# A change to a kernel

A Trainium2 kernel in raw Bass. Each change is traced through the code before it is run; then its result is given, and at the end why.

## The inputs

The reference program's inputs, by name, type and shape:

~~~text
x: float32 [8, 512, 256]
fside_16xSxS_0: float32 [16, 512, 512]
cond_64: float32 [8, 64]
mask_BxS_bk0: bool [8, 512]
L0_cond_g_in: float32 [256]
L0_cond_null_attn_bias: float32 [16]
L0_cond_Wq: float32 [256, 1024]
L0_cond_Wkv: float32 [256, 128]
L0_cond_Wo: float32 [1024, 256]
L0_cond_g_out: float32 [256]
L0_ffn_weight: float32 [256, 256]
L0_ffn_gate_w: float32 [8, 256]
L0_ffn_lora_U: float32 [8, 16, 256]
L0_ffn_lora_V: float32 [8, 256, 16]
~~~

## The kernel

This version passes the check below. Parts that the changes do not touch are left out, as marked.

~~~python
from contextlib import ExitStack
import concourse.bass as bass
from concourse import mybir
ALU = mybir.AluOpType
ACT = mybir.ActivationFunctionType
AX = mybir.AxisListType
F32 = mybir.dt.float32
BF16 = mybir.dt.bfloat16
U8 = mybir.dt.uint8
I32 = mybir.dt.int32
P = 128
B, N, D = 8, 512, 256
H, DH = 16, 64
INNER = H * DH
DC = D // P
MC = INNER // P
QT = N // P
E, R = 8, 16
EPS = 1e-5
SCALE = DH ** -0.5
FAR = 1e30
FW = D + E * R + E
PART = 4
class Layout:
    def __init__(self, late):
        self.late = late
        self.rounds = 1 if late else B
        self.preps = 2 if late else 1
        self.tiles = PART * self.preps
        self.nk = [P if late else P * (t + 1) for t in range(self.tiles)]
        self.k0 = [P * (t % PART) if late else 0 for t in range(self.tiles)]
        self.units = []
        for t in range(self.tiles):
            per = {P: 4, 2 * P: 2}.get(self.nk[t], 1)
            self.units += [(t, h, per) for h in range(0, H, per)]
        self.nu = len(self.units)
        self.first_side = 1 if late else 0
        self.sides = self.tiles + self.first_side
        self.batches = [[-1], [0, 1, 2, 3], [4, 5], [6, 7]] if late else [[0, 1, 2, 3]]
        self.last_unit = {(t, h // 8): u for u, (t, h, _) in enumerate(self.units)}
        self.side = {}
        u1 = {-1: -7, **{t: self.last_unit[t, 1] for t in range(self.tiles)}}
        for t in range(self.tiles):
            for hf in range(2):
                self.put(self.last_unit[t, hf], HALF_STAGES, t, hf)
        for t in range(-self.first_side, self.tiles):
            self.put(u1[t], TILE_STAGES, t, 0)
        self.pairs = []
        for k, batch in enumerate(self.batches):
            self.put(u1[batch[-1]], BATCH_STAGES, batch[-1], k)
            for m in range(0, len(batch), 2):
                self.put(u1[batch[-1]] + 2 * m, PAIR_STAGES, batch[-1], len(self.pairs))
                self.pairs.append((k, batch[m:m + 2]))
        self.steps = max(self.side) + 1
        self.order = [(n, x) for n in range(self.steps) for x in self.side.get(n, ())]
        self.x_uses = [x for _, x in self.order if x[0] in ("turn", "xtt", "tgt")]
        self.f_uses = [x for _, x in self.order if x[0] in ("ffn", "lora")]
    def put(self, start, stages, t, k):
        for lag, name in stages:
            pieces = self.side.setdefault(start + lag, [])
            pieces.append((name, t, k))
            pieces.sort(key=lambda x: (x[1], STAGE_ORDER.index(x[0]), x[2]))
    def at(self, n):
        return self.side.get(n, ())
HALF_STAGES = ((0, "delta"), (1, "p0"), (2, "den"), (4, "ctx"), (6, "turn"))
TILE_STAGES = ((7, "out"), (8, "out_end"), (9, "stat"), (10, "norm"), (11, "xtt"), (12, "ffn"), (13, "base"))
BATCH_STAGES = ((14, "gmax"), (15, "gexp"), (16, "gate"), (17, "tgt"))
PAIR_STAGES = ((18, "lora"), (19, "fin"))
STAGE_ORDER = [name for stages in (HALF_STAGES, TILE_STAGES, BATCH_STAGES, PAIR_STAGES) for _, name in stages]
def attention_ffn(nc, x_d, bias_d, cond_d, mask_d, g_in_d, nb_d, wq_d, wkv_d, wo_d, g_out_d,
                  w_d, gate_d, u_d, v_d, out_d):
    ctx = ExitStack()
    with ctx:
        def sb(name, shape, dt=F32):
            return ctx.enter_context(nc.sbuf_tensor(name, shape, dt))
        def bank(name):
            return ctx.enter_context(nc.psum_tensor(name, [P, 512], F32))
        def sem(name):
            return ctx.enter_context(nc.semaphore(name))
# ... lines 80 to 82 left out
        wkk = sb("wkk", [P, DC, P])
        wvn = sb("wvn", [P, DC, DH + H])
        wo = sb("wo", [P, MC, D])
        wcat = sb("wcat", [P, DC, FW])
        vcat = sb("vcat", [P, D])
        g_in = sb("g_in", [P, DC])
        g_out = sb("g_out", [P, DC])
        null_k = sb("null_k", [P, DH])
        null_v = sb("null_v", [P, DH])
        null_vt = sb("null_vt", [P, 1])
        null_ctx = sb("null_ctx", [P, P])
        null_bias = sb("null_bias", [P, H])
        y_null = sb("y_null", [P, D])
        pick = sb("pick", [P, P], BF16)
        mask_room = sb("mask_room", [P, B * N // 2])
        mask_far = mask_room[:, :].bitcast(BF16).rearrange("p (b n) -> p b n", b=B)
        mask_late = mask_room[:, 0:B * P].rearrange("p (b n) -> p b n", b=B)
        mask_row = sb("mask_row", [1, B, N], U8)
        xn_t = sb("xn_t", [P, DC, N])
        q_all = sb("q_all", [P, MC, N])
        kt_all = sb("kt_all", [P, 2, N])
        v_all = sb("v_all", [P, 2, PART, DH])
        ns_all = sb("ns_all", [P, 2, PART, H])
        probs = sb("probs", [P, 3, 512])
        xn = probs[:, 0:2, :].rearrange("p a (j d) -> p (a j) d", d=D)
        probs_t = sb("probs_t", [P, 2, 512])
        attn = sb("attn", [P, 2, 512])
        null_part = sb("null_part", [P, 2, 512])
        attn_t = sb("attn_t", [P, MC, P])
        xt = sb("xt", [P, D])
        xt_t = sb("xt_t", [P, DC, P])
        tg = sb("tg", [P, PART, E * R])
        tg_t = sb("tg_t", [P, PART, P])
# ... lines 116 to 118 left out
        rstd = sb("rstd", [P, 2 * PART])
        half = sb("half", [P, 2 * PART])
        neg_max = sb("neg_max", [P, 2, H])
        sums = sb("sums", [P, 2, H])
# ... lines 123 to 128 left out
        gate_s = sb("gate_s", [P, 2, PART, E])
        gate_1 = sb("gate_1", [P, 3, PART])
        big = sb("big", [P, H * P * (1 + 2 + 3 + 4)])
        starts = [0, H * P, 3 * H * P, 6 * H * P]
        bias_all = [big[:, s:s + H * P * (j + 1)].rearrange("p (h k) -> p h k", h=H)
                    for j, s in enumerate(starts)]
        o = [0]
        def carve(n):
            o[0] += n
            return big[:, o[0] - n:o[0]]
        bias_late = carve(H * P).rearrange("p (h k) -> p h k", h=H)
        q_late = carve(MC * N).rearrange("p (m n) -> p m n", m=MC)
        kt_late = carve(2 * N).rearrange("p (e n) -> p e n", e=2)
        xn_late = carve(PART * D).rearrange("p (j d) -> p j d", j=PART)
        lora_in_late = carve(PART * (FW - D)).rearrange("p (j n) -> p j n", j=PART)
        w_raw = carve(2 * D).rearrange("p (o d) -> p o d", o=2)
        u_raw = carve(D)
        gate_raw = carve(D)
        v_raw = carve(2 * E * R).rearrange("p (o n) -> p o n", o=2)
        wkv_raw = carve(DC * P).rearrange("p (c n) -> p c n", c=DC)
        wqk = carve(DC * INNER).rearrange("p (c h e) -> p c h e", c=DC, h=H)
        mask_late_raw = carve(B * P // 4).bitcast(U8).rearrange("p (b n) -> p b n", b=B)
        bias_masked = carve(2 * H * P).rearrange("p (t h k) -> p t h k", t=2, h=H)
        s_bank = [bank("s_bank0"), bank("s_bank1")]
        t_bank = bank("t_bank")
        c_bank = [bank("c_bank0"), bank("c_bank1")]
        x_bank = bank("x_bank")
        o_bank = bank("o_bank")
        f_bank = bank("f_bank")
        q_banks = s_bank + [t_bank, x_bank]
        xn_banks = [o_bank, f_bank]
        NAMES = """x_late_in0 x_late_in1 x_rest_in wq_in wkv_in small_in mask_in mask_late_in bias_masked_ready mask_zero g_in_in null_k_in bias_in bias_in0 bias_in1 bias_in2 bias_in3 wo_in ffn_in
            ident_zero ident_ready consts_ready wq_scaled wkk_ready wqk_ready null_q_ready bias_neg
            bias_ready mask_ready ffn_ps0 ffn_ps1 wcat_ready vcat_ps vcat_ready null_ctx_ready
            stats_done mv_done var_done rstd_done xn_done xnt_ps xnt_dve xnt_act k_ps kt_done v_ps v_done
            q_ps q_act q_dve s_ps scores_done exp_done t_ps probs_t_done pv_done
            delta_done p0_done den_done rden_done p0n_done null_part_done attn_mul_done attn_done
            x_ps x_read o_ps ostat_done omv_done ovar_done orstd_done xt_done
            f_ps f_read lora_in_done gmax_done gsub_done gexp_done gsum_done grec_done gate_done tg_done rest_done
            stored rest_stored wait_taken flag_max flag_ready""".split()
        s = {n: sem(n) for n in NAMES}
        def at(r, per, n):
            return r * per + n
        def held(eng, r):
            if not isinstance(r, int):
                eng.sem_inc(s["wait_taken"], 1)
        def q_of(p):
            return q_late if p else q_all
        def xn_of(L, t):
            return xn_late[:, t - PART, :] if t >= PART else xn[:, t, :]
        def lora_in_of(L, t0, n):
            if t0 >= PART:
                return lora_in_late[:, t0 - PART:t0 - PART + n, :]
            return lora_in[:, max(t0, 0):max(t0, 0) + n, :]
        def x_use(L, piece):
            return L.x_uses.index(piece)
        def f_use(L, piece):
            return L.f_uses.index(piece)
        def kt_of(p):
            return kt_late if p else kt_all
        block = ctx.enter_context(nc.Block())
        def sp_setup(eng):
            eng.dma_start(mask_row.rearrange("a b n -> a (b n)"),
                          mask_d.rearrange("(a b) n -> a (b n)", a=1)).then_inc(s["mask_in"], 16)
            for k in range(2):
                eng.dma_start(x_all[:, PART * k:PART * (k + 1), QT - 1, :],
                              x_d[PART * k:PART * (k + 1), (QT - 1) * P:, :].rearrange("b p d -> p b d")).then_inc(s[f"x_late_in{k}"], 16)
                if k == 0:
                    eng.dma_start(wkv_raw, wkv_d.rearrange("(c p) n -> p c n", c=DC)).then_inc(s["wkv_in"], 16)
                    eng.dma_start(wq[:, :, :], wq_d.rearrange("(c p) n -> p c n", c=DC)).then_inc(s["wq_in"], 16)
            eng.dma_start(bias_late, bias_d[:, (QT - 1) * P:, (QT - 1) * P:]
                          .rearrange("h p k -> p h k")).then_inc(s["bias_in"], 16)
            eng.dma_start(w_raw, w_d.rearrange("(o p) d -> p o d", p=P)).then_inc(s["ffn_in"], 16)
# ... lines 202 to 210 left out
        def act_setup_dma(eng):
            with nc.allow_non_contiguous_dma("gains and the null value, one word a partition"):
                eng.dma_start(g_in[:, :], g_in_d.rearrange("(c p) -> p c", c=DC)).then_inc(s["g_in_in"], 16)
                eng.dma_start(null_k[:, :], cond_d[0:1, :].to_broadcast((P, DH))).then_inc(s["null_k_in"], 16)
                eng.dma_start(mask_late_raw, mask_d[:, (QT - 1) * P:].unsqueeze(0).to_broadcast((P, B, P))).then_inc(s["mask_late_in"], 16)
                eng.dma_start(null_bias[:, :], nb_d.rearrange("(a h) -> a h", a=1).to_broadcast((P, H))).then_inc(s["small_in"], 16)
                eng.dma_start(null_v[:, :], cond_d[1:2, :].to_broadcast((P, DH))).then_inc(s["small_in"], 16)
                for e in range(2):
                    eng.dma_start(null_vt[e * DH:(e + 1) * DH, :], cond_d[1:2, :].rearrange("a p -> p a")).then_inc(s["small_in"], 16)
                eng.dma_start(g_out[:, :], g_out_d.rearrange("(c p) -> p c", c=DC)).then_inc(s["small_in"], 16)
        SMALL = 5 * 16
        def pool_setup(eng):
            g = nc.gpsimd
            g.memset(ident[:, :], 0.0).then_inc(s["ident_zero"], 1)
            eng.wait_ge(s["ident_zero"], 1)
            g.affine_select(out=ident[:, :], in_=ident[:, :], compare_op=ALU.not_equal, fill=1.0, base=0,
                            pattern=[[-1, P]], channel_multiplier=1).then_inc(s["ident_ready"], 1)
            g.memset(pick[:, :], 0.0)
            g.memset(half[:, :], -0.5)
            g.memset(kt_all[:, :, :], 0.0)
            g.memset(kt_late, 0.0).then_inc(s["consts_ready"], 1)
            eng.wait_ge(s["consts_ready"], 1)
            g.memset(pick[0:1, :], 1.0).then_inc(s["consts_ready"], 1)
        def pool_null_key(eng):
            g = nc.gpsimd
            eng.wait_ge(s["null_k_in"], 16)
            for c in range(DC):
                eng.wait_ge(s["wq_scaled"], c + 1)
                g.tensor_tensor(wqk[:, c, :, :], wq[:, c, :].rearrange("p (h e) -> p h e", h=H),
                                null_k[:, None, :].to_broadcast((P, H, DH)), ALU.mult).then_inc(s["wqk_ready"], 1)
            eng.wait_ge(s["bias_neg"], 1)
            g.affine_select(out=bias_late, in_=bias_late, compare_op=ALU.is_ge, fill=FAR, base=0,
                            pattern=[[0, H], [-1, P]], channel_multiplier=1).then_inc(s["bias_ready"], 1)
        def pool_general_bias(eng):
            for j in range(QT):
                eng.wait_ge(s["bias_neg"], 2 + j)
                own = bias_all[j][:, :, j * P:(j + 1) * P]
                nc.gpsimd.affine_select(out=own, in_=own, compare_op=ALU.is_ge, fill=FAR, base=0,
                                        pattern=[[0, H], [-1, P]], channel_multiplier=1).then_inc(s["bias_ready"], 1)
        def pool_rstd(eng, L, r, p):
            ts = slice(PART * p, PART * (p + 1))
            eng.wait_ge(s["var_done"], at(r, L.preps, p + 1))
            nc.gpsimd.tensor_tensor(rstd[:, ts], mv[:, ts, 1], half[:, ts], ALU.pow).then_inc(s["rstd_done"], 1)
        def pool_mask(eng, u):
            t, h0, per = LATE.units[u]
            if u >= 8:
                eng.wait_ge(s["scores_done"], u - 7)
            nc.gpsimd.tensor_tensor(bias_masked[:, t % 2, h0:h0 + per, :], bias_late[:, h0:h0 + per, :],
                                    mask_late[:, t:t + 1, :].to_broadcast((P, per, P)), ALU.add).then_inc(s["bias_masked_ready"], 1)
        def pool_late_start(eng):
            pool_rstd(eng, LATE, 0, 0)
            pool_rstd(eng, LATE, 0, 1)
            pool_null_key(eng)
            eng.wait_ge(s["bias_ready"], 1)
            eng.wait_ge(s["mask_ready"], 1)
            for u in range(4):
                pool_mask(eng, u)
        def pool_round(eng, L, r):
            g = nc.gpsimd
            if L.late:
                eng.wait_ge(s["small_in"], SMALL)
            for n in range(L.steps):
                for name, t, hf in L.at(n):
                    i = 2 * t + hf
                    if name == "den":
# ... lines 276 to 278 left out
                        g.tensor_tensor(null_part[:, hf, :].rearrange("p (h e) -> p h e", h=8),
                                        small[:, 3, hf, :].unsqueeze(2).to_broadcast((P, 8, DH)),
                                        null_v[:, None, :].to_broadcast((P, 8, DH)), ALU.mult).then_inc(s["null_part_done"], 1)
                    if name == "ctx":
                        eng.wait_ge(s["null_part_done"], at(r, 2 * L.tiles, i + 1))
                        eng.wait_ge(s["attn_mul_done"], at(r, 2 * L.tiles, i + 1))
                        g.tensor_tensor(attn[:, hf, :], attn[:, hf, :], null_part[:, hf, :], ALU.add).then_inc(s["attn_done"], 1)
                    if name == "stat":
                        k = t + L.first_side
                        eng.wait_ge(s["ovar_done"], at(r, L.sides, k + 1))
                        g.tensor_tensor(orstd[:, :], omv[:, 1:2], half[:, 0:1], ALU.pow).then_inc(s["orstd_done"], 1)
                if L.late and n + 4 < L.nu:
                    pool_mask(eng, n + 4)
        def dve_flag(eng):
            v = nc.vector
            words = mask_row.rearrange("a b n -> a (b n)").bitcast(I32).rearrange("a (b n) -> a b n", b=B)
            eng.wait_ge(s["mask_in"], 16)
            v.tensor_reduce(flag_f[0:1, :], words[:, :, 0:(QT - 1) * P // 4], axis=AX.XY, op=ALU.max).then_inc(s["flag_max"], 1)
            eng.wait_ge(s["flag_max"], 1)
            v.tensor_scalar(flag[0:1, :], flag_f[0:1, :], 1.0, None, ALU.min).then_inc(s["flag_ready"], 1)
        def dve_wkv(eng):
            v = nc.vector
            eng.wait_ge(s["g_in_in"], 16)
            eng.wait_ge(s["wkv_in"], 16)
            for c in range(DC):
                v.tensor_scalar(wkk[:, c, 0:DH], wkv_raw[:, c, 0:DH], g_in[:, c:c + 1], None, ALU.mult)
                v.tensor_scalar(wkk[:, c, DH:P], wkv_raw[:, c, 0:DH], g_in[:, c:c + 1], None, ALU.mult)
                last = v.tensor_scalar(wvn[:, c, 0:DH], wkv_raw[:, c, DH:P], g_in[:, c:c + 1], None, ALU.mult)
            last.then_inc(s["wkk_ready"], 1)
        def dve_wq(eng):
            eng.wait_ge(s["wq_in"], 16)
            for c in range(DC):
                nc.vector.tensor_scalar(wq[:, c, :], wq[:, c, :], g_in[:, c:c + 1], -SCALE, ALU.mult, ALU.mult).then_inc(s["wq_scaled"], 1)
        def dve_bias(eng):
            eng.wait_ge(s["bias_in"], 16)
            nc.vector.tensor_scalar(bias_late, bias_late, -1.0, None, ALU.mult).then_inc(s["bias_neg"], 1)
        def dve_mask_late(eng):
            eng.wait_ge(s["mask_late_in"], 16)
            nc.vector.tensor_scalar(mask_late, mask_late_raw, -FAR, FAR, ALU.mult, ALU.add).then_inc(s["mask_ready"], 1)
        def dve_null_q(eng):
            for c in range(DC):
                eng.wait_ge(s["wqk_ready"], c + 1)
                nc.vector.tensor_reduce(wvn[:, c, DH:DH + H], wqk[:, c, :, :], axis=AX.X, op=ALU.add).then_inc(s["null_q_ready"], 1)
        def dve_ffn(eng):
            v = nc.vector
            eng.wait_ge(s["small_in"], SMALL)
            v.tensor_copy(null_ctx[:, :], null_vt[:, 0:1].to_broadcast((P, P))).then_inc(s["null_ctx_ready"], 1)
            for c, bk in enumerate((o_bank, f_bank)):
                eng.wait_ge(s[f"ffn_ps{c}"], 1)
                v.tensor_scalar(wcat[:, c, :], bk[:, 0:FW], g_out[:, c:c + 1], None, ALU.mult).then_inc(s["wcat_ready"], 1)
            eng.wait_ge(s["vcat_ps"], 1)
            v.tensor_scalar(vcat[:, :], o_bank[:, 0:D], 1.0 / R, None, ALU.mult).then_inc(s["vcat_ready"], 1)
        def dve_general_setup(eng):
            v = nc.vector
            dve_wkv(eng)
            dve_wq(eng)
            dve_bias(eng)
            dve_null_q(eng)
            v.memset(mask_room[:, :], 0.0).then_inc(s["mask_zero"], 1)
            eng.wait_ge(s["mask_zero"], 1)
            v.tensor_scalar(mask_far[0:1, :, :], mask_row[:, :, :], -FAR, FAR, ALU.mult, ALU.add).then_inc(s["mask_ready"], 1)
            for k in range(2):
                eng.wait_ge(s[f"x_late_in{k}"], 16)
            eng.wait_ge(s["x_rest_in"], 16 * B)
        def dve_general_bias(eng):
            for j in range(QT):
                eng.wait_ge(s[f"bias_in{j}"], 16)
                nc.vector.tensor_scalar(bias_all[j], bias_all[j], -1.0, None, ALU.mult).then_inc(s["bias_neg"], 1)
# ... lines 347 to 360 left out
        def dve_norm(eng, L, r, p):
            v = nc.vector
            eng.wait_ge(s["rstd_done"], at(r, L.preps, p + 1))
            for t in range(PART * p, PART * (p + 1)):
                xin = x_all[:, t, QT - 1, :] if L.late else x_all[:, r, t, :]
                v.tensor_scalar(xn_of(L, t), xin, mv[:, t, 0:1], rstd[:, t:t + 1], ALU.subtract, ALU.mult).then_inc(s["xn_done"], 1)
        def dve_project(eng, L, r, p, between=()):
# ... lines 368 to 370 left out
            for m in range(1, MC, 2):
                eng.wait_ge(s["q_ps"], at(r, MC * L.preps, MC * p + m + 1))
                v.tensor_copy(q_of(p)[:, m, :], q_banks[m % 4][:, :]).then_inc(s["q_dve"], 1)
                if m // 2 < len(between):
                    between[m // 2](eng)
# ... lines 376 to 380 left out
        def dve_late_start(eng):
            dve_stats(eng, LATE, 0, 0)
            dve_wkv(eng)
            dve_norm(eng, LATE, 0, 0)
            dve_wq(eng)
            dve_stats(eng, LATE, 0, 1)
            dve_norm(eng, LATE, 0, 1)
            dve_project(eng, LATE, 0, 0, (dve_mask_late, dve_bias, nothing_for, lambda e: (dve_null_q(e), dve_ffn(e))))
            dve_project(eng, LATE, 0, 1)
        def dve_rest(eng, b):
            if b == 0:
                eng.wait_ge(s["f_read"], f_use(LATE, ("lora", -1, 0)) + 1)
                eng.wait_ge(s["x_rest_in"], 16 * B)
            part = x_all[:, b, 0:QT - 1, :]
            nc.vector.tensor_tensor(part, part, y_null[:, None, :].to_broadcast((P, QT - 1, D)),
                                    ALU.add).then_inc(s["rest_done"], 1)
        def dve_round(eng, L, r):
            v = nc.vector
            for n in range(L.steps):
                for name, t, hf in L.at(n):
# ... lines 401 to 405 left out
                    if name == "base":
# ... lines 407 to 409 left out
                        if t < 0:
                            v.tensor_copy(y_null[:, :], f_bank[:, 0:D]).then_inc(s["f_read"], 1)
                        else:
                            row = x_all[:, t, QT - 1, :] if L.late else x_all[:, r, t, :]
                            v.tensor_tensor(row, f_bank[:, 0:D], row, ALU.add).then_inc(s["f_read"], 1)
                    if name == "fin":
# ... lines 416 to 420 left out
                        if t0 < 0:
                            row = y_null[:, None, :]
                        else:
                            row = x_all[:, t0:t0 + nt, QT - 1, :] if L.late else x_all[:, r, t0:t0 + nt, :]
                        v.tensor_tensor(row, f_bank[:, 0:nt * D].rearrange("p (b d) -> p b d", b=nt), row, ALU.add).then_inc(s["f_read"], 1)
                if n < L.nu:
                    t, h0, per = L.units[n]
                    nk = L.nk[t]
                    if n >= 3:
                        eng.wait_ge(s["t_ps"], at(r, L.nu, n - 2))
                    if n == 0:
                        eng.wait_ge(s["v_done"], at(r, L.preps, L.preps))
                        if not L.late:
                            eng.wait_ge(s["bias_ready"], 1 + QT)
                    if L.late:
                        eng.wait_ge(s["bias_masked_ready"], n + 1)
                    eng.wait_ge(s["s_ps"], at(r, L.nu, n + 1))
                    held(eng, r)
                    for i in range(per):
                        h = h0 + i
                        bias = bias_masked[:, t % 2, h, :] if L.late else bias_all[t][:, h, :]
                        last = v.tensor_tensor_reduce(
                            out=probs[:, n % 3, i * nk:(i + 1) * nk], in0=s_bank[n % 2][:, i * nk:(i + 1) * nk],
                            in1=bias, scale=1.0, scalar=ns_all[:, t // PART, t % PART, h:h + 1], op0=ALU.add,
                            op1=ALU.min, accum_out=neg_max[:, t % 2, h:h + 1])
                    last.then_inc(s["scores_done"], 1)
                for name, t, hf in L.at(n):
                    i, k, piece = 2 * t + hf, t + L.first_side, (name, t, hf)
                    hs = slice(8 * hf, 8 * hf + 8)
                    if name == "delta":
                        eng.wait_ge(s["scores_done"], at(r, L.nu, L.last_unit[t, hf] + 1))
                        v.tensor_tensor(small[:, 0, hf, :], neg_max[:, t % 2, hs], ns_all[:, t // PART, t % PART, hs],
                                        ALU.subtract).then_inc(s["delta_done"], 1)
                    if name == "den":
                        eng.wait_ge(s["p0_done"], at(r, 2 * L.tiles, i + 1))
                        eng.wait_ge(s["exp_done"], at(r, L.nu, L.last_unit[t, hf] + 1))
                        v.tensor_tensor(small[:, 2, hf, :], small[:, 1, hf, :], sums[:, t % 2, hs], ALU.add).then_inc(s["den_done"], 1)
                        eng.wait_ge(s["den_done"], at(r, 2 * L.tiles, i + 1))
# ... lines 459 to 461 left out
                    if name == "ctx":
                        eng.wait_ge(s["pv_done"], at(r, L.nu, L.last_unit[t, hf] + 1))
                        if t:
                            eng.wait_ge(s["x_ps"], at(r, len(L.x_uses), x_use(L, ("turn", t - 1, hf)) + 1))
                        v.tensor_tensor(attn[:, hf, :].rearrange("p (h e) -> p h e", h=8),
                                        c_bank[hf][:, :].rearrange("p (h e) -> p h e", h=8),
                                        small[:, 4, hf, :].unsqueeze(2).to_broadcast((P, 8, DH)), ALU.mult).then_inc(s["attn_mul_done"], 1)
                    if name == "stat":
                        eng.wait_ge(s["o_ps"], at(r, L.sides, k + 1))
# ... lines 471 to 476 left out
                    if name in ("gmax", "gate"):
                        batch = L.batches[hf]
                        nt = len(batch)
                        lin = lora_in_of(L, batch[0], nt)
                        wide = gate_1[:, :, 0:nt].unsqueeze(3)
                    if name == "gmax":
                        eng.wait_ge(s["lora_in_done"], at(r, L.sides, L.first_side + batch[-1] + 1))
                        v.tensor_reduce(gate_1[:, 0, 0:nt], lin[:, :, E * R:], axis=AX.X, op=ALU.max).then_inc(s["gmax_done"], 1)
                        eng.wait_ge(s["gmax_done"], at(r, len(L.batches), hf + 1))
                        v.tensor_tensor(gate_s[:, 0, 0:nt, :], lin[:, :, E * R:], wide[:, 0].to_broadcast((P, nt, E)),
                                        ALU.subtract).then_inc(s["gsub_done"], 1)
                    if name == "gate":
# ... lines 489 to 492 left out
                        eng.wait_ge(s["grec_done"], at(r, len(L.batches), hf + 1))
                        v.tensor_tensor(gate_s[:, 0, 0:nt, :], gate_s[:, 1, 0:nt, :], wide[:, 2].to_broadcast((P, nt, E)),
                                        ALU.mult).then_inc(s["gate_done"], 1)
                        eng.wait_ge(s["gate_done"], at(r, len(L.batches), hf + 1))
                        for b in range(nt):
                            last = v.tensor_tensor(tg[:, b, :].rearrange("p (e q) -> p e q", e=E),
                                                   lin[:, b, 0:E * R].rearrange("p (e q) -> p e q", e=E),
                                                   gate_s[:, 0, b, :].unsqueeze(2).to_broadcast((P, E, R)), ALU.mult)
                        last.then_inc(s["tg_done"], 1)
                if L.late and 12 <= n < 12 + B:
                    dve_rest(eng, n - 12)
        def act_round(eng, L, r):
            a = nc.scalar
            for p in range(L.preps):
                eng.wait_ge(s["xnt_ps"], at(r, 2 * L.preps, 2 * p + 2))
                a.activation(xn_t[:, 1, :], xn_banks[1][:, :], ACT.Copy).then_inc(s["xnt_act"], 1)
                eng.wait_ge(s["k_ps"], at(r, L.preps, p + 1))
                a.activation(kt_of(p)[0:DH, 0, :], c_bank[0][0:DH, :], ACT.Copy)
                a.activation(kt_of(p)[DH:P, 1, :], c_bank[0][DH:P, :], ACT.Copy).then_inc(s["kt_done"], 1)
                for m in range(0, MC, 2):
                    eng.wait_ge(s["q_ps"], at(r, MC * L.preps, MC * p + m + 1))
                    a.activation(q_of(p)[:, m, :], q_banks[m % 4][:, :], ACT.Copy).then_inc(s["q_act"], 1)
            for n in range(L.steps):
                for piece in L.at(n - 1):
                    name, t, hf = piece
                    if name in ("turn", "xtt", "tgt"):
                        eng.wait_ge(s["x_ps"], at(r, len(L.x_uses), x_use(L, piece) + 1))
                        if name == "turn":
                            to, w = attn_t[:, 4 * hf:4 * hf + 4, :], 4
                        elif name == "xtt":
                            to, w = xt_t[:, :, :], DC
                        else:
                            w = len(L.batches[hf])
                            to = tg_t[:, 0:w, :]
                        a.activation(to, x_bank[:, 0:w * P].rearrange("p (m q) -> p m q", m=w), ACT.Copy).then_inc(s["x_read"], 1)
                if 2 <= n < L.nu + 2:
                    u = n - 2
                    w = L.units[u][2] * L.nk[L.units[u][0]]
                    if u >= 2:
                        eng.wait_ge(s["pv_done"], at(r, L.nu, u - 1))
                    eng.wait_ge(s["t_ps"], at(r, L.nu, u + 1))
                    a.activation(probs_t[:, u % 2, 0:w], t_bank[:, 0:w], ACT.Copy).then_inc(s["probs_t_done"], 1)
                if n < L.nu:
                    t, h0, per = L.units[n]
                    nk = L.nk[t]
                    eng.wait_ge(s["scores_done"], at(r, L.nu, n + 1))
                    for i in range(per):
                        h = h0 + i
                        slot = probs[:, n % 3, i * nk:(i + 1) * nk]
                        last = a.activation(slot, slot, ACT.Exp, bias=neg_max[:, t % 2, h:h + 1], scale=-1.0,
                                            accum_out=sums[:, t % 2, h:h + 1])
                    last.then_inc(s["exp_done"], 1)
                for name, t, hf in L.at(n):
                    i, k, piece = 2 * t + hf, t + L.first_side, (name, t, hf)
                    if name == "p0":
                        eng.wait_ge(s["delta_done"], at(r, 2 * L.tiles, i + 1))
                        a.activation(small[:, 1, hf, :], small[:, 0, hf, :], ACT.Exp).then_inc(s["p0_done"], 1)
                    if name == "gexp":
                        nt = len(L.batches[hf])
                        eng.wait_ge(s["gsub_done"], at(r, len(L.batches), hf + 1))
                        a.activation(gate_s[:, 1, 0:nt, :], gate_s[:, 0, 0:nt, :], ACT.Exp).then_inc(s["gexp_done"], 1)
        def pe_setup(eng):
            pe = nc.tensor
            eng.wait_ge(s["ffn_in"], 16 * 5)
            for c, bk in enumerate((o_bank, f_bank)):
                cols = slice(c * P, (c + 1) * P)
                for o2 in range(2):
                    pe.transpose(bk[:, o2 * P:(o2 + 1) * P], w_raw[:, o2, cols], ident[:, :])
                pe.transpose(bk[:, D:D + P], u_raw[:, cols], ident[:, :])
                pe.transpose(bk[:, D + P:FW], gate_raw[0:E, cols], ident[0:E, 0:E]).then_inc(s[f"ffn_ps{c}"], 1)
            eng.wait_ge(s["wcat_ready"], 1)
            pe.transpose(o_bank[:, 0:P], v_raw[:, 0, :], ident[:, :])
            pe.transpose(o_bank[:, P:D], v_raw[:, 1, :], ident[:, :]).then_inc(s["vcat_ps"], 1)
        def pe_project(eng, L, r, first):
            pe = nc.tensor
            if first:
                eng.wait_ge(s["ident_ready"], 1)
            for p in range(L.preps):
# ... lines 571 to 585 left out
                if p:
                    eng.wait_ge(s["kt_done"], at(r, L.preps, p))
                for c in range(DC):
                    last = pe.matmul(c_bank[0][:, :], wkk[:, c, :], xn_t[:, c, :], start=(c == 0), stop=(c == DC - 1))
                last.then_inc(s["k_ps"], 1)
                for m in range(MC):
                    if first and p == 0 and m == 0:
                        eng.wait_ge(s["wq_scaled"], DC)
                    if m >= 4 or p:
                        eng.wait_ge(s["q_dve" if m % 2 else "q_act"], at(r, 4 * L.preps, 4 * p + m // 2 - 1))
                    for c in range(DC):
                        last = pe.matmul(q_banks[m % 4][:, :], wq[:, c, m * P:(m + 1) * P], xn_t[:, c, :],
# ... lines 598 to 604 left out
                for j in range(PART):
                    for c in range(DC):
                        last = pe.matmul(c_bank[1][:, j * (DH + H):(j + 1) * (DH + H)], xn_t[:, c, j * P:(j + 1) * P],
                                         wvn[:, c, :], start=(c == 0), stop=(c == DC - 1))
                last.then_inc(s["v_ps"], 1)
        def pe_round(eng, L, r, first):
            pe = nc.tensor
            eng.wait_ge(s["q_act"], at(r, 4 * L.preps, 4 * L.preps))
            eng.wait_ge(s["q_dve"], at(r, 4 * L.preps, 4 * L.preps))
            eng.wait_ge(s["kt_done"], at(r, L.preps, L.preps))
            eng.wait_ge(s["v_done"], at(r, L.preps, L.preps))
            if first:
                if not L.late:
                    eng.wait_ge(s["mask_ready"], 1)
                eng.wait_ge(s["consts_ready"], 2)
                eng.wait_ge(s["null_ctx_ready"], 1)
                eng.wait_ge(s["vcat_ready"], 1)
                eng.wait_ge(s["wcat_ready"], 2)
                eng.wait_ge(s["wo_in"], 16)
            def free_x(piece):
                if x_use(L, piece):
                    eng.wait_ge(s["x_read"], at(r, len(L.x_uses), x_use(L, piece)))
            def free_f(piece):
                if f_use(L, piece):
                    eng.wait_ge(s["f_read"], at(r, len(L.f_uses), f_use(L, piece)))
            for n in range(L.steps):
                if n < L.nu:
                    t, h0, per = L.units[n]
                    nk, k0, p, j = L.nk[t], L.k0[t], t // PART, t % PART
                    bk = s_bank[n % 2]
                    if n >= 2:
                        eng.wait_ge(s["scores_done"], at(r, L.nu, n - 1))
                    if not L.late:
                        pe.matmul(bk[:, 0:per * nk], pick[:, :], mask_far[:, r, 0:nk].unsqueeze(1).to_broadcast((P, per, nk)),
                                  start=True, stop=False)
                    if per == 1:
                        last = pe.matmul(bk[:, 0:nk], q_of(p)[:, h0 // 2, j * P:(j + 1) * P],
                                         kt_of(p)[:, h0 % 2, k0:k0 + nk], start=False, stop=True)
                    else:
                        for i in range(0, per, 2):
                            last = pe.matmul(bk[:, i * nk:(i + 2) * nk].rearrange("p (e k) -> p e k", e=2),
                                             q_of(p)[:, (h0 + i) // 2, j * P:(j + 1) * P],
                                             kt_of(p)[:, :, k0:k0 + nk], start=L.late, stop=(L.late or i == per - 2))
                    last.then_inc(s["s_ps"], 1)
                if 2 <= n < L.nu + 2:
                    u = n - 2
                    t, h0, per = L.units[u]
                    if u >= 1:
                        eng.wait_ge(s["probs_t_done"], at(r, L.nu, u))
                    eng.wait_ge(s["exp_done"], at(r, L.nu, u + 1))
                    for i in range(per * L.nk[t] // P):
                        last = pe.transpose(t_bank[:, i * P:(i + 1) * P], probs[:, u % 3, i * P:(i + 1) * P], ident[:, :])
                    last.then_inc(s["t_ps"], 1)
                if 3 <= n < L.nu + 3:
                    u = n - 3
                    t, h0, per = L.units[u]
                    nb = L.nk[t] // P
                    if h0 % 8 == 0 and t:
                        eng.wait_ge(s["attn_mul_done"], at(r, 2 * L.tiles, 2 * (t - 1) + h0 // 8 + 1))
                    eng.wait_ge(s["probs_t_done"], at(r, L.nu, u + 1))
                    for i in range(per):
                        h = h0 + i
                        for kb in range(nb):
                            last = pe.matmul(c_bank[h // 8][:, (h % 8) * DH:(h % 8 + 1) * DH],
                                             probs_t[:, u % 2, (i * nb + kb) * P:(i * nb + kb + 1) * P],
                                             v_all[:, t // PART, L.k0[t] // P + kb, :], start=(kb == 0), stop=(kb == nb - 1))
                    last.then_inc(s["pv_done"], 1)
                for name, t, hf in L.at(n):
                    i, k, piece = 2 * t + hf, t + L.first_side, (name, t, hf)
                    if name == "turn":
                        free_x(piece)
                        eng.wait_ge(s["attn_done"], at(r, 2 * L.tiles, i + 1))
                        for m in range(4):
                            last = pe.transpose(x_bank[:, m * P:(m + 1) * P], attn[:, hf, m * P:(m + 1) * P], ident[:, :])
                        last.then_inc(s["x_ps"], 1)
                    if name in ("out", "out_end"):
                        if t >= 0:
                            eng.wait_ge(s["x_read"], at(r, len(L.x_uses), x_use(L, ("turn", t, name == "out_end")) + 1))
                        if name == "out" and k:
                            eng.wait_ge(s["xt_done"], at(r, L.sides, k))
                        for m in range(4) if name == "out" else range(4, MC):
                            last = pe.matmul(o_bank[:, 0:D], null_ctx[:, :] if t < 0 else attn_t[:, m, :], wo[:, m, :],
                                             start=(m == 0), stop=(m == MC - 1))
                        if name == "out_end":
                            last.then_inc(s["o_ps"], 1)
                    if name == "xtt":
                        free_x(piece)
                        eng.wait_ge(s["xt_done"], at(r, L.sides, k + 1))
                        for c in range(DC):
                            last = pe.transpose(x_bank[:, c * P:(c + 1) * P], xt[:, c * P:(c + 1) * P], ident[:, :])
                        last.then_inc(s["x_ps"], 1)
                    if name == "ffn":
# ... lines 697 to 715 left out
        LATE, ALL = Layout(True), Layout(False)
        def sp_general_bias(eng):
            eng.wait_ge(s["bias_ready"], 1)
            eng.wait_ge(s["vcat_ready"], 1)
            eng.wait_ge(s["null_q_ready"], DC)
            eng.wait_ge(s["mask_late_in"], 16)
            eng.wait_ge(s["consts_ready"], 2)
            for j in range(QT):
                eng.dma_start(bias_all[j], bias_d[:, j * P:(j + 1) * P, 0:(j + 1) * P]
                              .rearrange("h p k -> p h k")).then_inc(s[f"bias_in{j}"], 16)
        def sp_round(eng, L, r):
# ... lines 727 to 731 left out
            for name, t, hf in L.f_uses:
# ... lines 733 to 739 left out
                else:
                    rows = out_d[bass.ds(r, 1), t0 * P:(t0 + nt) * P, :]
                    eng.dma_start(rows.rearrange("a (t p) d -> p (a t) d", p=P),
                                  x_all[:, r, t0:t0 + nt, :]).then_inc(s["stored"], 16)
        def paths(eng, late, general, body, finish=lambda L: None):
            eng.wait_ge(s["flag_ready"], 1)
            early = eng.value_load(flag[0:1, 0:1], min_val=0, max_val=1)
# ... lines 747 to 756 left out
        def nothing():
            pass
        def nothing_for(eng):
            pass
        @block.sync
        def _(sp):
            sp_setup(sp)
            paths(sp, nothing, lambda: sp_general_bias(sp), lambda L, r, first: sp_round(sp, L, r),
                  lambda L: sp.wait_ge(s["stored"], 16 * (B + B // 2 if L.late else B * QT // 2)))
        @block.gpsimd
        def _(pool):
            pool_setup(pool)
            paths(pool, lambda: pool_late_start(pool), lambda: pool_null_key(pool),
                  lambda L, r, first: (
                      None if L.late else (pool_rstd(pool, L, r, 0), pool_general_bias(pool) if first else None),
                      pool_round(pool, L, r)))
        @block.scalar
        def _(act):
            act_setup_dma(act)
            paths(act, nothing, nothing, lambda L, r, first: act_round(act, L, r))
        @block.vector
        def _(dve):
            dve_flag(dve)
            paths(dve, lambda: dve_late_start(dve), lambda: dve_general_setup(dve), lambda L, r, first: (
                None if L.late else (dve_stats(dve, L, r, 0), dve_norm(dve, L, r, 0),
                                     dve_project(dve, L, r, 0, (nothing_for, nothing_for, nothing_for, dve_ffn) if first else ()),
                                     dve_general_bias(dve) if first else None),
                dve_round(dve, L, r)))
        @block.tensor
        def _(pe):
            paths(pe, nothing, nothing, lambda L, r, first: (
                pe_project(pe, L, r, first), pe_round(pe, L, r, first)))
_INS = ["x", "fside_16xSxS_0", "cond_64", "mask_BxS_bk0", "L0_cond_g_in", "L0_cond_null_attn_bias", "L0_cond_Wq",
        "L0_cond_Wkv", "L0_cond_Wo", "L0_cond_g_out", "L0_ffn_weight", "L0_ffn_gate_w", "L0_ffn_lora_U",
        "L0_ffn_lora_V"]
def kernel(**inputs):
# ... lines 793 to 798 left out
    for name in _INS:
        a = np.ascontiguousarray(inputs[name])
        arrays[f"in_{name}"] = a
        args.append(nc.dram_tensor(f"in_{name}", a.shape, mb.dt.from_np(a.dtype), kind="ExternalInput").ap())
    args.append(nc.dram_tensor("out", (B, N, D), mb.dt.float32, kind="ExternalOutput").ap())
# ... lines 804 to 807 left out
~~~

## The check

Each version is built for the chip and then run in the instruction-level simulator with its race detector on. The run must end, and the outputs must be finite and agree with the reference within bounds. A version can fail by a data race, a semaphore race, a deadlock, NaN or inf, wrong values, a read of memory that it has not written, or a refusal by the build. The simulator fills memory that was never written with NaN and refuses most reads of bytes that still belong to an earlier tile.

## Change 1, to the kernel above

~~~diff
--- before.py
+++ after.py
@@ -32,7 +32,7 @@
         self.units = []
         for t in range(self.tiles):
             per = {P: 4, 2 * P: 2}.get(self.nk[t], 1)
-            self.units += [(t, h, per) for h in range(0, H, per)]
+            self.units += [(t, h + e, per) for h in range(0, H, 2 * per) for e in range(2)]
         self.nu = len(self.units)
         self.first_side = 1 if late else 0
         self.sides = self.tiles + self.first_side
@@ -100,7 +100,7 @@
         mask_row = sb("mask_row", [1, B, N], U8)
         xn_t = sb("xn_t", [P, DC, N])
         q_all = sb("q_all", [P, MC, N])
-        kt_all = sb("kt_all", [P, 2, N])
+        kt_all = sb("kt_all", [P, N])
         v_all = sb("v_all", [P, 2, PART, DH])
         ns_all = sb("ns_all", [P, 2, PART, H])
         probs = sb("probs", [P, 3, 512])
@@ -138,7 +138,7 @@
             return big[:, o[0] - n:o[0]]
         bias_late = carve(H * P).rearrange("p (h k) -> p h k", h=H)
         q_late = carve(MC * N).rearrange("p (m n) -> p m n", m=MC)
-        kt_late = carve(2 * N).rearrange("p (e n) -> p e n", e=2)
+        kt_late = carve(N)
         xn_late = carve(PART * D).rearrange("p (j d) -> p j d", j=PART)
         lora_in_late = carve(PART * (FW - D)).rearrange("p (j n) -> p j n", j=PART)
         w_raw = carve(2 * D).rearrange("p (o d) -> p o d", o=2)
@@ -226,9 +226,7 @@
             g.affine_select(out=ident[:, :], in_=ident[:, :], compare_op=ALU.not_equal, fill=1.0, base=0,
                             pattern=[[-1, P]], channel_multiplier=1).then_inc(s["ident_ready"], 1)
             g.memset(pick[:, :], 0.0)
-            g.memset(half[:, :], -0.5)
-            g.memset(kt_all[:, :, :], 0.0)
-            g.memset(kt_late, 0.0).then_inc(s["consts_ready"], 1)
+            g.memset(half[:, :], -0.5).then_inc(s["consts_ready"], 1)
             eng.wait_ge(s["consts_ready"], 1)
             g.memset(pick[0:1, :], 1.0).then_inc(s["consts_ready"], 1)
         def pool_null_key(eng):
@@ -255,7 +253,7 @@
             t, h0, per = LATE.units[u]
             if u >= 8:
                 eng.wait_ge(s["scores_done"], u - 7)
-            nc.gpsimd.tensor_tensor(bias_masked[:, t % 2, h0:h0 + per, :], bias_late[:, h0:h0 + per, :],
+            nc.gpsimd.tensor_tensor(bias_masked[:, t % 2, h0:h0 + 2 * per - 1:2, :], bias_late[:, h0:h0 + 2 * per - 1:2, :],
                                     mask_late[:, t:t + 1, :].to_broadcast((P, per, P)), ALU.add).then_inc(s["bias_masked_ready"], 1)
         def pool_late_start(eng):
             pool_rstd(eng, LATE, 0, 0)
@@ -434,10 +432,10 @@
                             eng.wait_ge(s["bias_ready"], 1 + QT)
                     if L.late:
                         eng.wait_ge(s["bias_masked_ready"], n + 1)
-                    eng.wait_ge(s["s_ps"], at(r, L.nu, n + 1))
+                    eng.wait_ge(s["s_ps"], at(r, L.nu // 2, n // 2 + 1))
                     held(eng, r)
                     for i in range(per):
-                        h = h0 + i
+                        h = h0 + 2 * i
                         bias = bias_masked[:, t % 2, h, :] if L.late else bias_all[t][:, h, :]
                         last = v.tensor_tensor_reduce(
                             out=probs[:, n % 3, i * nk:(i + 1) * nk], in0=s_bank[n % 2][:, i * nk:(i + 1) * nk],
@@ -507,8 +505,7 @@
                 eng.wait_ge(s["xnt_ps"], at(r, 2 * L.preps, 2 * p + 2))
                 a.activation(xn_t[:, 1, :], xn_banks[1][:, :], ACT.Copy).then_inc(s["xnt_act"], 1)
                 eng.wait_ge(s["k_ps"], at(r, L.preps, p + 1))
-                a.activation(kt_of(p)[0:DH, 0, :], c_bank[0][0:DH, :], ACT.Copy)
-                a.activation(kt_of(p)[DH:P, 1, :], c_bank[0][DH:P, :], ACT.Copy).then_inc(s["kt_done"], 1)
+                a.activation(kt_of(p)[:, :], c_bank[0][:, :], ACT.Copy).then_inc(s["kt_done"], 1)
                 for m in range(0, MC, 2):
                     eng.wait_ge(s["q_ps"], at(r, MC * L.preps, MC * p + m + 1))
                     a.activation(q_of(p)[:, m, :], q_banks[m % 4][:, :], ACT.Copy).then_inc(s["q_act"], 1)
@@ -537,7 +534,7 @@
                     nk = L.nk[t]
                     eng.wait_ge(s["scores_done"], at(r, L.nu, n + 1))
                     for i in range(per):
-                        h = h0 + i
+                        h = h0 + 2 * i
                         slot = probs[:, n % 3, i * nk:(i + 1) * nk]
                         last = a.activation(slot, slot, ACT.Exp, bias=neg_max[:, t % 2, h:h + 1], scale=-1.0,
                                             accum_out=sums[:, t % 2, h:h + 1])
@@ -628,23 +625,20 @@
                 if f_use(L, piece):
                     eng.wait_ge(s["f_read"], at(r, len(L.f_uses), f_use(L, piece)))
             for n in range(L.steps):
-                if n < L.nu:
+                if n < L.nu and n % 2 == 0:
                     t, h0, per = L.units[n]
                     nk, k0, p, j = L.nk[t], L.k0[t], t // PART, t % PART
-                    bk = s_bank[n % 2]
-                    if n >= 2:
-                        eng.wait_ge(s["scores_done"], at(r, L.nu, n - 1))
+                    if n:
+                        eng.wait_ge(s["scores_done"], at(r, L.nu, n))
                     if not L.late:
-                        pe.matmul(bk[:, 0:per * nk], pick[:, :], mask_far[:, r, 0:nk].unsqueeze(1).to_broadcast((P, per, nk)),
-                                  start=True, stop=False)
-                    if per == 1:
-                        last = pe.matmul(bk[:, 0:nk], q_of(p)[:, h0 // 2, j * P:(j + 1) * P],
-                                         kt_of(p)[:, h0 % 2, k0:k0 + nk], start=False, stop=True)
-                    else:
-                        for i in range(0, per, 2):
-                            last = pe.matmul(bk[:, i * nk:(i + 2) * nk].rearrange("p (e k) -> p e k", e=2),
-                                             q_of(p)[:, (h0 + i) // 2, j * P:(j + 1) * P],
-                                             kt_of(p)[:, :, k0:k0 + nk], start=L.late, stop=(L.late or i == per - 2))
+                        for e in range(2):
+                            pe.matmul(s_bank[e][:, 0:per * nk], pick[:, :],
+                                      mask_far[:, r, 0:nk].unsqueeze(1).to_broadcast((P, per, nk)), start=True, stop=False)
+                    for i in range(per):
+                        for e in range(2):
+                            rows = slice(DH * e, DH * (e + 1))
+                            last = pe.matmul(s_bank[e][:, i * nk:(i + 1) * nk], q_of(p)[rows, h0 // 2 + i, j * P:(j + 1) * P],
+                                             kt_of(p)[rows, k0:k0 + nk], start=L.late, stop=(L.late or i == per - 1))
                     last.then_inc(s["s_ps"], 1)
                 if 2 <= n < L.nu + 2:
                     u = n - 2
@@ -663,7 +657,7 @@
                         eng.wait_ge(s["attn_mul_done"], at(r, 2 * L.tiles, 2 * (t - 1) + h0 // 8 + 1))
                     eng.wait_ge(s["probs_t_done"], at(r, L.nu, u + 1))
                     for i in range(per):
-                        h = h0 + i
+                        h = h0 + 2 * i
                         for kb in range(nb):
                             last = pe.matmul(c_bank[h // 8][:, (h % 8) * DH:(h % 8 + 1) * DH],
                                              probs_t[:, u % 2, (i * nb + kb) * P:(i * nb + kb + 1) * P],
~~~

### Trace

1. Hunks in order.
- `units`: each pair of units now covers one group of `2*per` heads, even heads then odd heads.
- `kt_all` goes from `[P, 2, N]` to `[P, N]`, and `kt_late` from `carve(2 * N)` to `carve(N)`. Later carves of `big` move down 512 words.
- `pool_setup`: the two key memsets go, and the first `consts_ready` increment moves to the `half` memset.
- `pool_mask`: head slices get step 2.
- DVE scores: `s_ps` wait becomes `at(r, L.nu // 2, n // 2 + 1)`, and `h = h0 + 2 * i`.
- ACT: one full key copy replaces two half copies, and exp uses `h0 + 2 * i`.
- PE: scores for units n and n+1 are issued at even n into both `s_bank`s, with 64-row operands. The `scores_done` wait becomes n.
- PE value product: `h = h0 + 2 * i`.

2. Does the unit list still cover each head once? Late, per=4: `range(0, 16, 8)` gives (t,0), (t,1), (t,8), (t,9). The heads are 0,2,4,6 / 1,3,5,7 / 8,10,12,14 / 9,11,13,15. General, nk=256, per=2: h0 = 0,1,4,5,8,9,12,13, with heads 0,2 / 1,3 and so on up to 12,14 / 13,15. With per=1, h0 runs 0..15. The counts are 32 late and 4+8+16+16 = 44 general, both unchanged. Every tile starts at an even unit (0, 4, 12, 28 in general), so a pair never crosses tiles.

3. Do the halves still end where the side stages expect? `last_unit[t, h // 8]` keeps the last u. Late tile 0 gives half 0 → 1 and half 1 → 3. Unit 1 holds the odd heads of 0..7, so at its end all of 0..7 are done. `delta`, `den` and `ctx` read contiguous slices of 8 after that unit. The schedule of side stages is therefore the same.

4. Heads against the score operands. PE at even n reads `q_of(p)[rows, h0 // 2 + i, ...]`. For n=0 the indices are 0..3; for n=2, h0=8, they are 4..7. A chunk m of q holds head 2m in rows 0:64 and 2m+1 in rows 64:128 (INNER columns m*P..). Bank e column block i receives head h0+2i+e. DVE unit n reads `s_bank[n % 2]` with h = (h0+e)+2i. General last pair, n=42: h0=14, chunk 7, heads 14 and 15. All match.

5. Are key rows 64:128 a copy of the keys? `dve_wkv` writes `wkk[:, c, 0:DH]` and `wkk[:, c, DH:P]` from the same `wkv_raw[:, c, 0:DH]`, so `c_bank[0]` holds K in both halves. `a.activation(kt_of(p)[:, :], c_bank[0][:, :], ...)` writes all 128×512 elements. No part of either key buffer needs the removed zeros, because each matmul contracts only its own 64 rows. `pe_round` waits `kt_done` for all preps before reading. No NaN can enter here.

6. Operand legality. Both score operands start at partition 0 or 64, 64 rows each. The Trainium skill's TensorE page allows start partitions 0/32/64/96, row position following the SBUF operands. Output is 128 partitions of fp32, at most 512 columns: 4*128, 2*256, 384, 512. It fits one bank.

7. Can two row tiles meet in one bank? The Trainium skill's PSUM page warns that TensorE writes from different row tiles of one tiling mode into one bank and quadrant collide. Here rows 0:64 always go to `s_bank[0]` and rows 64:128 always to `s_bank[1]`. In the general path `pick` uses all 128 rows, so it shares row groups with each later half, and PE matmuls start and complete in program order. This is the new access closest to a rule, and the bank index `s_bank[e]` keeps the two half tiles apart.

8. Accumulate bits. Late: each matmul has `start=True` and owns its columns; clearing bits leaves the data of earlier blocks, and nothing adds to them. General: the mask matmul with `start=True` covers 0:per*nk in each bank, then `start=False` adds once per block. For per=1, i=0 closes the group. The interleave of banks opens no second group in either.

9. Bank reuse. At n=2 PE waits `scores_done` ≥ 2, so units 0 and 1 are read. At n=30 late it waits 30. Both banks are free of DVE reads before either is rewritten. At n=0, `q_act` and `q_dve` full counts clear the projection's readers.

10. `s_ps` counts. PE increments once per pair, on the last e=1 matmul; matmuls complete in order, so bank 0 is covered too. DVE at n=0 and n=1 waits 1, at n=30 and 31 waits 16 = nu//2. General n=43 waits 22, and the next round starts at 22+1. PE is the only printed incrementer. `held` still runs once a unit, so its count is unchanged; `paths` is left out in part.

11. Does the stronger PE wait close a cycle? PE step n now needs DVE scores of unit n-1. These need `t_ps` ≥ n-3, set at PE step n-2, and the `s_ps` of the previous pair, from PE step n-2. They need `bias_masked_ready` ≥ n, from Pool step n-5, which waits scores n-8 (u-7 with u = n-1). DVE side work of step ≤ n-2 needs PE results as follows: `ctx` needs `pv_done` from one step earlier and, for t above 0, the `x_ps` of the previous tile's `turn`, also from an earlier step, and `stat` needs `o_ps` one step earlier. `den` needs `p0_done` from ACT one step earlier, whose probs copy needs PE of that same earlier step. Printed stages before the scores at n-1 depend on earlier PE steps by lag (12→13, 18→19); their waits are left out. Nothing reaches PE step n. No cycle.

12. Value product guard: `if h0 % 8 == 0 and t` still fires at the first unit of each half (h0 0 and 8), since odd-head units follow. `h // 8` for h=7 is 0 and for 15 is 1. `c_bank` reuse stays guarded.

13. `pool_mask` slices: h0=9 gives `9:16:2` → 9,11,13,15, four heads, in bounds; h0=0 gives `0:7:2`. Both slices step along the free dimension, with dim 0 untouched. Reuse at u≥8: unit u-8 has the same heads and `t % 2`, and the wait `u - 7` covers its read.

14. `pool_setup`: is the second `pick` write ordered after the first? Each Q7 core runs its share in order, and `consts_ready` ≥ 1 comes on the `half` memset, which every core completes after its `pick` share. The total is still 2, as `pe_round` and `sp_general_bias` wait. With `kt_late` no longer memset, no write of it can trail into the general bias.

15. Carve shift. All carves share the running offset, so none overlap, and the total falls by 512 words. `sp_general_bias` waits for all users before overwriting the whole of `big`, independent of offsets. `mask_late_raw` keeps a word-aligned start.

16. Weighing. No fault was found. The riskiest new access is the pair of 64-row matmuls issued side by side, closed by `s_bank[e]` and by the wait `at(r, L.nu, n)`. Remaining doubt lies in how the full-row mask matmul before a half-row one is treated. A pass is the likely result.

Verdict before the run: it passes the check (chance of passing: 86 in 100).

### Result

The version passed the check.

## Why change 1 passed

A near version failed with a data race:

~~~text
PsumBankConflict: PSUM bank conflict (core 0): DVE READ(s_bank0) and the earlier PE WRITE(s_bank0) both use PSUM bank 0, partitions 0-31, and nothing orders them: the earlier instruction is PE instruction #89 and engine DVE is only synchronized with PE instructions through #82.
Prior Instruction I-3489 :  PE Matmult out=[dt.float32@s_bank0_set+384:[[512, 128], [1, 128]]] in=[dt.float32@kt_all_set:[[512, 64], [1, 128]], dt.float32@q_all_set+1536:[[4096, 64], [1, 128]]] start_tensor_calc=True stop_tensor_calc=True tile_size=(64, 128) tile_position=(0, 0) 
[cut]
~~~

From that version to this one (the hunks that bear on the fault; 3 others are left out):

~~~diff
--- before.py
+++ after.py
@@ -33,5 +33,5 @@
         for t in range(self.tiles):
             per = {P: 4, 2 * P: 2}.get(self.nk[t], 1)
-            self.units += [(t, h, per) for h in range(0, H, per)]
+            self.units += [(t, h + e, per) for h in range(0, H, 2 * per) for e in range(2)]
         self.nu = len(self.units)
         self.first_side = 1 if late else 0
@@ -181,9 +181,4 @@
                 return lora_in_late[:, t0 - PART:t0 - PART + n, :]
             return lora_in[:, max(t0, 0):max(t0, 0) + n, :]
-        def scores_of(L, n, h, heads):
-            t, h0, per = L.units[n]
-            nk = L.nk[t]
-            start = 0 if per == 1 else (n % 2) * 256 + (h - h0) // 2 * nk
-            return s_bank[h % 2][:, start:start + heads * nk]
         def x_use(L, piece):
             return L.x_uses.index(piece)
@@ -438,11 +433,11 @@
                     if L.late:
                         eng.wait_ge(s["bias_masked_ready"], n + 1)
-                    eng.wait_ge(s["s_ps"], at(r, L.nu, n + 1))
+                    eng.wait_ge(s["s_ps"], at(r, L.nu // 2, n // 2 + 1))
                     held(eng, r)
                     for i in range(per):
-                        h = h0 + i
+                        h = h0 + 2 * i
                         bias = bias_masked[:, t % 2, h, :] if L.late else bias_all[t][:, h, :]
                         last = v.tensor_tensor_reduce(
-                            out=probs[:, n % 3, i * nk:(i + 1) * nk], in0=scores_of(L, n, h, 1),
+                            out=probs[:, n % 3, i * nk:(i + 1) * nk], in0=s_bank[n % 2][:, i * nk:(i + 1) * nk],
                             in1=bias, scale=1.0, scalar=ns_all[:, t // PART, t % PART, h:h + 1], op0=ALU.add,
                             op1=ALU.min, accum_out=neg_max[:, t % 2, h:h + 1])
@@ -631,20 +626,18 @@
                     eng.wait_ge(s["f_read"], at(r, len(L.f_uses), f_use(L, piece)))
             for n in range(L.steps):
-                if n < L.nu:
+                if n < L.nu and n % 2 == 0:
                     t, h0, per = L.units[n]
                     nk, k0, p, j = L.nk[t], L.k0[t], t // PART, t % PART
-                    if n >= 2:
-                        eng.wait_ge(s["scores_done"], at(r, L.nu, n - 1))
+                    if n:
+                        eng.wait_ge(s["scores_done"], at(r, L.nu, n))
                     if not L.late:
-                        in_bank = max(per // 2, 1)
-                        for h in range(h0, h0 + min(per, 2)):
-                            pe.matmul(scores_of(L, n, h, in_bank), pick[:, :],
-                                      mask_far[:, r, 0:nk].unsqueeze(1).to_broadcast((P, in_bank, nk)),
-                                      start=True, stop=False)
+                        for e in range(2):
+                            pe.matmul(s_bank[e][:, 0:per * nk], pick[:, :],
+                                      mask_far[:, r, 0:nk].unsqueeze(1).to_broadcast((P, per, nk)), start=True, stop=False)
                     for i in range(per):
-                        h = h0 + i
-                        e = slice(DH * (h % 2), DH * (h % 2 + 1))
-                        last = pe.matmul(scores_of(L, n, h, 1), q_of(p)[e, h // 2, j * P:(j + 1) * P],
-                                         kt_of(p)[e, k0:k0 + nk], start=L.late, stop=(L.late or h // 2 == (h0 + per - 1) // 2))
+                        for e in range(2):
+                            rows = slice(DH * e, DH * (e + 1))
+                            last = pe.matmul(s_bank[e][:, i * nk:(i + 1) * nk], q_of(p)[rows, h0 // 2 + i, j * P:(j + 1) * P],
+                                             kt_of(p)[rows, k0:k0 + nk], start=L.late, stop=(L.late or i == per - 1))
                     last.then_inc(s["s_ps"], 1)
                 if 2 <= n < L.nu + 2:
~~~

The weak point is that one pass of 64-row matmuls fills both score banks, while DVE reads a bank for the whole of a unit. In the near version `scores_of` chose the bank by `h % 2` and, where `per` is above 1, only the column half by `(n % 2) * 256`, so such units n and n+1 shared both banks. PE waited for `scores_done` at n - 1, and only for n >= 2. The printed write fits unit 1 of the late path: column 384 = 256 + 128, and q offset 1536 = chunk 3, so head 6, with `start` true. Nothing ordered it against a DVE read of `s_bank0`, likely unit 0's. Disjoint columns do not help: the Trainium skill's PSUM page states that two engines collide per bank and 32-partition quadrant, and the message reports the same.

The passing version fills both banks only at even n, and for every n above 0 after `eng.wait_ge(s["scores_done"], at(r, L.nu, n))`. Every earlier unit, both members of the last pair included, has then been read. DVE takes `s_bank[n % 2]` after `n // 2 + 1` pair increments. No score matmul is issued until the next even step, and that one waits. The reordered `units` make each unit all even or all odd heads, so a unit lives in one bank. `s_bank[e]` also keeps the two row tiles in separate banks.

The trace in hindsight. Step 9 decided it: PE waits for 2 scored units at n=2 and 30 at n=30, so both banks have been read before either is rewritten. Step 10 supplies the other direction, with waits of 1 for units 0 and 1, 16 for unit 31 and 22 for unit 43. Step 7 covers row tiles in different banks. 

Step 11 rested partly on left-out waits of the side stages, and step 10 noted that `paths` is left out. The pass settles for the simulator that no cycle exists on the runs made. If a checked run took the general path, it also settles the doubt of step 16 about the full-row mask matmul; which paths ran is not printed, and the chip was not run.

To carry over. When matmuls are regrouped so that one issue fills several PSUM banks, check that the producer waits for every reader of each whole bank, since disjoint columns of one bank do not separate PE from DVE.
